# A change to a kernel

A Trainium2 kernel in Tile for eight cores. Each change is traced through the code before it is run; then its result is given, and at the end why.

## The inputs

From the reference program:

~~~python
kernel_name = 'mk_xattn_ffn_d1_seqx_r8_21a750'
~~~

The reference program's inputs, by name, type and shape, before any split over the cores:

~~~text
x: bfloat16 [16, 128, 256]
ctx_2048: bfloat16 [16, 128, 256]
L0_xattn_Wq: bfloat16 [256, 256]
L0_xattn_Wk: bfloat16 [64, 256]
L0_xattn_Wv: bfloat16 [64, 256]
L0_xattn_Wfc: bfloat16 [256, 256]
L0_xattn_bfc: bfloat16 [256]
L0_ffn_w_router: bfloat16 [256, 16]
L0_ffn_we1: bfloat16 [16, 256, 128]
L0_ffn_we3: bfloat16 [16, 256, 128]
L0_ffn_we2: bfloat16 [16, 128, 256]
L0_ffn_ws1: bfloat16 [256, 512]
L0_ffn_ws3: bfloat16 [256, 512]
L0_ffn_ws2: bfloat16 [512, 256]
~~~

## The kernel

This version passes the check below.

~~~python
from contextlib import ExitStack
from concourse import bass, libnrt, mybir
BF = mybir.dt.bfloat16
F32 = mybir.dt.float32
ACT = mybir.ActivationFunctionType
ALU = mybir.AluOpType
AX = mybir.AxisListType
ENG = mybir.EngineType
CORES = ("core_a", "core_b", "hbm")
D = 256
E = 16
SHIFT = 32.0
def input_shard_spec():
    return {
        "x": (CORES, None, None),
        "ctx_2048": (CORES, None, None),
    }
def kernel(tc, ins, outs):
    nc = tc.nc
    out = outs[0]
    with (
        tc.sbuf_pool(name="const", bufs=1) as cp,
        tc.sbuf_pool(name="work", bufs=2) as wp,
        tc.psum_pool(name="sm", bufs=2) as psm,
        tc.psum_pool(name="avp", bufs=1) as pav,
        tc.psum_pool(name="flp", bufs=1) as pfl,
        ExitStack() as late,
    ):
        early = ExitStack()
        pbig = early.enter_context(tc.psum_pool(name="big", bufs=2))
        ph = []
        redoing = []
        def ctile(shape, dt, name):
            return cp.tile(shape, dt, name=name)
        xt = ctile([128, 2, D], BF, "xt")
        ct = ctile([128, 2, D], BF, "ct")
        wq = ctile([128, 2, D], BF, "wq")
        wk = ctile([128, 128], BF, "wk")
        wv = ctile([128, 128], BF, "wv")
        wfc = ctile([128, 2, D], BF, "wfc")
        bfc = ctile([128, D], BF, "bfc")
        wr = ctile([128, 2, E], BF, "wr")
        we1 = ctile([128, E, 2, 128], BF, "we1")
        we3 = ctile([128, E, 2, 128], BF, "we3")
        we2 = ctile([128, E, D], BF, "we2")
        ws1 = ctile([128, 2, 512], BF, "ws1")
        ws3 = ctile([128, 2, 512], BF, "ws3")
        ws2 = ctile([128, 4, D], BF, "ws2")
        nc.sync.dma_start(out=xt[:, 0], in_=ins["x"][0])
        nc.sync.dma_start(out=wq[:], in_=ins["L0_xattn_Wq"][:].rearrange("(t p) d -> p t d", p=128))
        nc.sync.dma_start(out=ct[:, 0], in_=ins["ctx_2048"][0])
        nc.sync.dma_start(out=wk[:], in_=ins["L0_xattn_Wk"][:].rearrange("f (k j) -> k f j", k=2))
        nc.sync.dma_start(out=xt[:, 1], in_=ins["x"][1])
        nc.sync.dma_start(out=ct[:, 1], in_=ins["ctx_2048"][1])
        nc.sync.dma_start(out=wv[:], in_=ins["L0_xattn_Wv"][:].rearrange("f (k j) -> k f j", k=2))
        ident = ctile([128, 128], BF, "ident")
        mk4 = ctile([128, 4, 4], F32, "mk4")
        mask = ctile([128, 4], F32, "mask")
        shift = ctile([128, 1], F32, "shift")
        nhalf = ctile([128, 1], F32, "nhalf")
        dummy = ctile([1, 1], F32, "dummy")
        vaug = ctile([128, 2, 8, 9], BF, "vaug")
        def dma_weights():
            nc.sync.dma_start(out=wfc[:], in_=ins["L0_xattn_Wfc"][:].rearrange("(t p) d -> p t d", p=128))
            nc.sync.dma_start(out=bfc[:], in_=ins["L0_xattn_bfc"][:].unsqueeze(0).broadcast_to([128, D]))
            nc.sync.dma_start(out=wr[:], in_=ins["L0_ffn_w_router"][:].rearrange("(p t) e -> p t e", t=2))
            nc.sync.dma_start(out=ws1[:], in_=ins["L0_ffn_ws1"][:].rearrange("(p t) h -> p t h", t=2))
            nc.sync.dma_start(out=ws3[:], in_=ins["L0_ffn_ws3"][:].rearrange("(p t) h -> p t h", t=2))
            nc.sync.dma_start(out=ws2[:], in_=ins["L0_ffn_ws2"][:].rearrange("(t p) d -> p t d", p=128))
            for q in range(4):
                es = slice(4 * q, 4 * q + 4)
                nc.sync.dma_start(out=we1[:, es], in_=ins["L0_ffn_we1"][es].rearrange("e (p t) h -> p e t h", t=2))
                nc.sync.dma_start(out=we3[:, es], in_=ins["L0_ffn_we3"][es].rearrange("e (p t) h -> p e t h", t=2))
                nc.sync.dma_start(out=we2[:, es], in_=ins["L0_ffn_we2"][es].rearrange("e p d -> p e d"))
        dma_weights()
        def w(shape, dt, tag, bufs=2):
            return wp.tile(shape, dt, name=tag, tag=tag, bufs=bufs)
        def sm(shape, dt, name):
            if redoing:
                return ph[0].tile(shape, dt, name=name, tag="hp")
            return psm.tile(shape, dt, name=name, tag="sm")
        def avt(shape, dt, name):
            return pav.tile(shape, dt, name=name, tag="av")
        zt = ctile([128, 512], BF, "zt")
        scr = []
        def fill(n, cols=128):
            if not scr:
                scr.append(pfl.tile([128, 512], F32, name="fill", tag="fill"))
            for _ in range(n):
                nc.tensor.matmul(scr[0][:, 0:cols], lhsT=zt[:, 0:128], rhs=zt[:, 0:cols], start=True, stop=True)
        def bn(src):
            st = w([128, 6], F32, "st")
            nc.vector.bn_stats(st[:], src)
            return st
        def aggr(st):
            mv = w([128, 2], F32, "mv")
            nc.vector.bn_aggr(mv[:], st[:])
            return mv
        def rstd(mv):
            rs = w([128, 1], F32, "rs")
            nc.vector.tensor_scalar_add(rs[:], mv[:, 1:2], 1e-5)
            nc.gpsimd.tensor_tensor(out=rs[:], in0=rs[:], in1=nhalf[:], op=ALU.pow)
            return rs
        def sub_mean(src, mv):
            xc = w([128, D], BF, "xc")
            nc.vector.tensor_scalar(out=xc[:], in0=src, scalar1=mv[:, 0:1], scalar2=None, op0=ALU.subtract)
            return xc
        def center(src, st):
            mv = aggr(st)
            rs = rstd(mv)
            return sub_mean(src, mv), rs
        def diag(rs):
            dg = w([128, 128], BF, "dg")
            nc.vector.tensor_scalar(out=dg[:], in0=ident[:], scalar1=rs[:], scalar2=None, op0=ALU.mult)
            return dg
        def flat(t):
            return t[:].rearrange("p a b -> p (a b)")
        ctT = ctile([128, 2, 2, 128], BF, "ctT")
        wkT = ctile([128, 2, 8, 4, 8], BF, "wkT")
        wvT = ctile([128, 2, 64], BF, "wvT")
        wqT = ctile([128, 2, 2, 128], BF, "wqT")
        wfcT = ctile([128, 2, 2, 128], BF, "wfcT")
        kTm = ctile([128, 2, 2, 4, 128], BF, "kTm")
        qT = ctile([128, 2, 2, 128], BF, "qT")
        mask_b = mask[:].unsqueeze(2).broadcast_to([128, 4, 128])
        def ctx_T(b):
            ps = sm([128, 2, 128], BF, "ctps") if b == 0 else avt([128, 2, 128], BF, "ctps")
            for kt in range(2):
                nc.tensor.transpose(ps[:, kt], ct[:, b, kt * 128:(kt + 1) * 128], ident[:])
            nc.scalar.copy(ctT[:, b], ps[:])
        def wk_T():
            for kt in range(2):
                ps = avt([128, 2, 64], BF, "wkps") if kt == 0 else pbig.tile([128, 2, 64], BF, name="wkps", tag="big")
                nc.tensor.transpose(ps[:].rearrange("p k f -> p (k f)"), wk[:], ident[:])
                (nc.vector.tensor_copy, nc.scalar.copy)[kt](
                    wkT[:, kt], ps[:, kt].rearrange("p (g d) -> p g d", d=8).unsqueeze(2).broadcast_to([128, 8, 4, 8]))
        def wv_T():
            ps = sm([128, 2, 64], BF, "wvps")
            nc.tensor.transpose(ps[:].rearrange("p k f -> p (k f)"), wv[:], ident[:])
            nc.vector.tensor_copy(wvT[:], ps[:])
        wqps = {}
        def wq_T(ft):
            ps = pbig.tile([128, 2, 128], BF, name="wqps", tag="big") if ft == 0 else sm([128, 2, 128], BF, "wqps")
            for kt in range(2):
                nc.tensor.transpose(ps[:, kt], wq[:, ft, kt * 128:(kt + 1) * 128], ident[:])
            wqps[ft] = ps
        def wq_copy(ft):
            (nc.scalar.copy, nc.vector.tensor_copy)[ft](wqT[:, ft], wqps[ft][:])
        wfps = []
        def wfc_T():
            scr.clear()
            ps = pfl.tile([128, 4, 128], BF, name="wfps", tag="fill")
            for i in range(4):
                nc.tensor.transpose(ps[:, i], wfc[:, i % 2, (i // 2) * 128:(i // 2 + 1) * 128], ident[:])
            wfps.append(ps)
        def wfc_T_copy():
            nc.vector.tensor_copy(wfcT[:].rearrange("p a b c -> p (a b c)"), flat(wfps[0]))
        def v_proj(b):
            ps = sm([128, 64], F32, "vps")
            for kt in range(2):
                nc.tensor.matmul(ps[:], lhsT=ctT[:, b, kt], rhs=wvT[:, kt], start=kt == 0, stop=kt == 1)
            nc.vector.tensor_copy(vaug[:, b, :, 0:8], ps[:].rearrange("p (g d) -> p g d", d=8))
        def k_mm(ps, b, gs):
            for kt in range(2):
                nc.tensor.matmul(ps, lhsT=wkT[:, kt, gs * 4:(gs + 1) * 4].rearrange("p g r d -> p (g r d)"),
                                 rhs=ctT[:, b, kt], start=kt == 0, stop=kt == 1)
        kps0 = {}
        def k_proj0(gs):
            if gs == 0:
                for i in (1, 0):
                    kps0[-i] = pbig.tile([128, 128], F32, name="kps", tag="big")
                    k_mm(kps0[-i][:], 0, 0)
            else:
                kps0[gs] = avt([128, 128], F32, "kps")
                k_mm(kps0[gs][:], 0, gs)
        def k_mask_dve(gs, h0=0):
            n = 4 - h0
            nc.vector.tensor_tensor(out=kTm[:, 0, gs, h0:4], in0=kps0[-1 if h0 else gs][:].unsqueeze(1).broadcast_to([128, n, 128]),
                                    in1=mask[:, h0:4].unsqueeze(2).broadcast_to([128, n, 128]), op=ALU.mult)
        def k_mask_act(gs, hh):
            nc.scalar.activation(out=kTm[:, 0, gs, hh], in_=kps0[gs][:], func=ACT.Copy, scale=mask[:, hh:hh + 1])
        def k_proj1():
            ps = avt([128, 2, 128], F32, "kps1")
            for gs in range(2):
                k_mm(ps[:, gs], 1, gs)
            kt1 = w([128, 2, 128], BF, "kt1", bufs=1)
            nc.vector.tensor_copy(kt1[:], ps[:])
            for gs in range(2):
                nc.gpsimd.tensor_tensor(out=kTm[:, 1, gs], in0=kt1[:, gs].unsqueeze(1).broadcast_to([128, 4, 128]),
                                        in1=mask_b, op=ALU.mult)
        xnTs = {}
        def xn_T(b, xc, dg):
            ps = sm([128, 2, 128], F32, "xnps")
            for kt in range(2):
                nc.tensor.matmul(ps[:, kt], lhsT=xc[:, kt * 128:(kt + 1) * 128], rhs=dg[:], start=True, stop=True)
            xnT = w([128, 2, 128], BF, "xnT")
            nc.vector.tensor_copy(xnT[:], ps[:])
            xnTs[b] = xnT
        def q_mm(ps, b, gs):
            for kt in range(2):
                nc.tensor.matmul(ps, lhsT=wqT[:, gs, kt], rhs=xnTs[b][:, kt], start=kt == 0, stop=kt == 1)
        x0T = ctile([128, 2, 128], BF, "x0T")
        xc0T = ctile([128, 2, 128], BF, "xc0T")
        def x0_T():
            ps = sm([128, 2, 128], BF, "x0ps")
            for kt in range(2):
                nc.tensor.transpose(ps[:, kt], xt[:, 0, kt * 128:(kt + 1) * 128], ident[:])
            nc.scalar.copy(x0T[:], ps[:])
        def x0_center():
            ps = sm([128, 128], F32, "meanps")
            for kt in range(2):
                nc.tensor.matmul(ps[:], lhsT=mean256[:], rhs=x0T[:, kt], start=kt == 0, stop=kt == 1)
            nc.vector.tensor_tensor(out=xc0T[:], in0=x0T[:], in1=ps[:].unsqueeze(1).broadcast_to([128, 2, 128]),
                                    op=ALU.subtract)
        u0ps, u0s = {}, {}
        def u_mm(gs):
            u0ps[gs] = sm([128, 128], F32, "ups")
            for kt in range(2):
                nc.tensor.matmul(u0ps[gs][:], lhsT=xc0T[:, kt], rhs=wqT[:, gs, kt], start=kt == 0, stop=kt == 1)
        def u_copy(gs):
            u0s[gs] = w([128, 128], BF, "u0")
            nc.vector.tensor_copy(u0s[gs][:], u0ps[gs][:])
        def q_proj0(gs, ndg):
            ps = sm([128, 128], F32, "qps")
            nc.tensor.matmul(ps[:], lhsT=u0s[gs][:], rhs=ndg[:], start=True, stop=True)
            nc.vector.tensor_copy(qT[:, 0, gs], ps[:])
        def q_proj1():
            ps = sm([128, 2, 128], F32, "qps1")
            for gs in range(2):
                q_mm(ps[:, gs], 1, gs)
            for gs in range(2):
                nc.vector.tensor_copy(qT[:, 1, gs], ps[:, gs])
        exs = {}
        avs = {}
        def scores(b, c):
            gs, gp = divmod(c, 2)
            sc = pbig.tile([128, 2, 4, 128], F32, name="sc", tag="big")
            for hh in (2, 3, 0, 1):
                for j in range(2):
                    r = 32 * (gp * 2 + j)
                    nc.tensor.matmul(sc[:, j, hh], lhsT=kTm[r:r + 32, b, gs, hh], rhs=qT[r:r + 32, b, gs],
                                     start=True, stop=True)
            ex = w([128, 8, 128], BF, "ex", bufs=8)
            nc.scalar.activation(out=flat(ex), in_=sc[:].rearrange("p a b c -> p (a b c)"), func=ACT.Exp,
                                 scale=8 ** -0.5, bias=shift[:])
            exs[b, c] = ex
        def av(b, c):
            if b == 1:
                if c == 0:
                    t = sm([128, 32, 9], F32, "avB")
                    avs[b] = [t[:, 0:16], t[:, 16:32], t]
            elif c == 0:
                avs[b] = [avt([128, 16, 9], F32, "av")]
            elif c == 2:
                avs[b].append(sm([128, 16, 9], F32, "avB"))
            t, h0 = avs[b][c // 2], 8 * (c % 2)
            for j in range(2):
                for hh in range(4):
                    nc.tensor.matmul(t[:, h0 + j * 4 + hh], lhsT=exs[b, c][:, j * 4 + hh],
                                     rhs=vaug[:, b, c * 2 + j], start=True, stop=True)
        oTs = {}
        def attn_rec(b, part):
            nc.vector.reciprocal(recs[:, b, 16 * part:16 * part + 16], avs[b][part][:, :, 8])
        def attn_out(b, part):
            o = w([128, 16, 8], BF, f"o{part}")
            rec = recs[:, b, 16 * part:16 * part + 16]
            nc.vector.tensor_tensor(out=o[:], in0=avs[b][part][:, :, 0:8],
                                    in1=rec.unsqueeze(2).broadcast_to([128, 16, 8]), op=ALU.mult)
            os_[b, part] = o[:]
        def attn_rec_all(b):
            nc.vector.reciprocal(recs[:, b], avs[b][2][:, :, 8])
        def attn_out_all(b):
            o = w([128, 32, 8], BF, "oall")
            nc.vector.tensor_tensor(out=o[:], in0=avs[b][2][:, :, 0:8],
                                    in1=recs[:, b].unsqueeze(2).broadcast_to([128, 32, 8]), op=ALU.mult)
            for part in range(2):
                os_[b, part] = o[:, 16 * part:16 * part + 16]
        os_ = {}
        recs = ctile([128, 2, 32], F32, "recs")
        clamped = ctile([128, 2, 32], F32, "clamped")
        fine = ctile([128, 1], F32, "fine")
        fineb = ctile([128, 1], BF, "fineb")
        onec = ctile([128, 128], BF, "onec")
        mean256 = ctile([128, 128], BF, "mean256")
        flag = ctile([1, 1], mybir.dt.int32, "flag")
        def guard_a():
            nc.gpsimd.tensor_scalar(out=clamped[:], in0=recs[:], scalar1=1e-25, scalar2=1e30, op0=ALU.max, op1=ALU.min)
        def guard_b():
            nc.vector.scalar_tensor_tensor(out=clamped[:], in0=clamped[:], scalar=1.0, in1=recs[:], op0=ALU.mult,
                                           op1=ALU.is_equal, accum_out=fine[:])
            nc.gpsimd.tensor_copy(fineb[:], fine[:])
        def guard_c():
            ps = pfl.tile([128, 1], F32, name="flps", tag="fill")
            nc.tensor.matmul(ps[:], lhsT=onec[:], rhs=fineb[:], start=True, stop=True)
            nc.vector.tensor_scalar(out=flag[:], in0=ps[0:1], scalar1=8192.0, scalar2=None, op0=ALU.not_equal)
        ops_ = {}
        def attn_T(b, gs):
            ops_[b] = sm([128, 128], BF, "ops")
            nc.tensor.transpose(ops_[b][:], os_[b, gs].rearrange("p a b -> p (a b)"), ident[:])
        def oT_copy(b, gs):
            oTs[b, gs] = w([128, 128], BF, f"oT{gs}")
            nc.vector.tensor_copy(oTs[b, gs][:], ops_[b][:])
        xTs, cws, fpss = {}, {}, {}
        xs = [ctile([128, D], F32, f"x1{b}") for b in range(2)]
        def fc_pre(b):
            fps = (sm if redoing else avt)([128, D], F32, "fps")
            nc.tensor.matmul(fps[:], lhsT=ident[:], rhs=xt[:, b], start=True, stop=False)
            nc.tensor.matmul(fps[:], lhsT=ident[:], rhs=bfc[:], start=False, stop=False)
            fpss[b] = fps
        def fc(b, kt):
            nc.tensor.matmul(fpss[b][:], lhsT=oTs[b, kt][:], rhs=wfcT[:, kt].rearrange("p a b -> p (a b)"),
                             start=False, stop=kt == 1)
        def x1_copy(b):
            (nc.vector.tensor_copy if b == 0 else nc.scalar.copy)(xs[b][:], fpss[b][:])
        x2ps_ = {}
        def x2_T(b, xc, dg):
            ps = sm([128, 2, 128], F32, "x2ps")
            for kt in range(2):
                nc.tensor.matmul(ps[:, kt], lhsT=xc[:].rearrange("p (k t) -> p k t", t=2)[:, :, kt], rhs=dg[:],
                                 start=True, stop=True)
            x2ps_[b] = ps
        def xT_copy(b):
            xT = w([128, 2, 128], BF, "xT")
            nc.vector.tensor_copy(xT[:], x2ps_[b][:])
            xTs[b] = xT
        rt = {}
        cwp = [ctile([128, 128], BF, f"cwp{b}") for b in range(2)]
        lpss = {}
        def router_mm(b):
            lps = pfl.tile([128, E], F32, name="lps", tag="fill")
            for kt in range(2):
                nc.tensor.matmul(lps[:], lhsT=xTs[b][:, kt], rhs=wr[:, kt], start=kt == 0, stop=kt == 1)
            lpss[b] = lps
        def r_max(b):
            m8 = w([128, 8], F32, "m8")
            nc.vector.max(m8[:], lpss[b][:])
            rt[b, "m8"] = m8
        def r_th(b):
            nhm = w([128, 1], F32, "nhm")
            nc.vector.tensor_scalar_mul(nhm[:], rt[b, "m8"][:, 0:1], -0.5)
            th = w([128, E], F32, "th")
            nc.scalar.activation(out=th[:], in_=lpss[b][:], func=ACT.Tanh, scale=0.5, bias=nhm[:])
            nc.vector.memset(rt[b, "m8"][:, 4:8], 3e38)
            rt[b, "th"] = th
        def r_mr(b):
            mr = w([128, E], F32, "mr")
            nc.vector.match_replace(mr[:], rt[b, "m8"][:], lpss[b][:], -3e38)
            rt[b, "mr"] = mr
        def r_den(b):
            den = w([128, E], F32, "den")
            nc.vector.tensor_scalar(out=den[:], in0=rt[b, "th"][:], scalar1=-1.0, scalar2=1.0, op0=ALU.mult, op1=ALU.add)
            rt[b, "den"] = den
        def r_rcp(b):
            den = rt[b, "den"]
            nc.vector.reciprocal(den[:], den[:])
        def r_ew(b):
            ew = w([128, E], F32, "ew")
            nc.vector.scalar_tensor_tensor(out=ew[:], in0=rt[b, "th"][:], scalar=1.0, in1=rt[b, "den"][:], op0=ALU.add,
                                           op1=ALU.mult)
            rt[b, "ew"] = ew
        def r_es(b):
            es = w([128, E], F32, "es")
            ssum = w([128, 1], F32, "ssum")
            nc.vector.scalar_tensor_tensor(out=es[:], in0=rt[b, "mr"][:], scalar=-3e38, in1=rt[b, "ew"][:],
                                           op0=ALU.is_equal, op1=ALU.mult, accum_out=ssum[:])
            rt[b, "es"] = es, ssum
        def r_sr(b):
            ssum = rt[b, "es"][1]
            nc.vector.reciprocal(ssum[:], ssum[:])
        def r_cw(b):
            es, ssum = rt[b, "es"]
            cw = cwp[b]
            nc.vector.tensor_scalar(out=cw[:, 0:E], in0=es[:], scalar1=ssum[:], scalar2=0.8, op0=ALU.mult, op1=ALU.mult)
            cws[b] = cw
        def cw_bcast(b):
            ps = pfl.tile([128, 128], F32, name="cwps", tag="fill")
            nc.tensor.matmul(ps[:], lhsT=cws[b][:], rhs=ident[:], start=True, stop=True)
            cwps_[b] = ps
        cwps_ = {}
        def cw_send(b):
            ps = cwps_[b]
            cwT = w([E, 128], BF, "cwT")
            nc.scalar.copy(cwT[:], ps[0:E])
            dr = tc.dram_tile([E, 128], BF, name=f"cwd{b}")
            nc.sync.dma_start(out=dr[:], in_=cwT[:])
            cb = w([128, E, 128], BF, "cb")
            nc.sync.dma_start(out=cb[:], in_=dr[:].unsqueeze(0).broadcast_to([128, E, 128]))
            cbs[b] = cb
        gts, yps_, cbs = {}, {}, {}
        ys = [ctile([128, D], BF, f"y{b}") for b in range(2)]
        order = [(b, q) for b in range(2) for q in range(-1, 4)]
        sls = {}
        hps = {}
        def Hmm(i, v):
            b, q = order[i]
            hp = ph[0].tile([128, 4, 128], F32, name="hp", tag="hp")
            for u in range(4):
                for kt in range(2):
                    lw = (ws1, ws3)[v][:, kt, u * 128:(u + 1) * 128] if q < 0 else (we1, we3)[v][:, 4 * q + u, kt]
                    nc.tensor.matmul(hp[:, u], lhsT=lw, rhs=xTs[b][:, kt], start=kt == 0, stop=kt == 1)
            hps[i, v] = hp
        def Ha(i, v):
            b, q = order[i]
            t = w([128, 512], BF, ("sl", "h3")[v], bufs=4)
            nc.scalar.activation(out=t[:], in_=flat(hps[i, v]), func=(ACT.Silu, ACT.Copy)[v],
                                 scale=0.2 if v and q < 0 else 1.0)
            sls[i, v] = t
        def H(i):
            for v in range(2):
                Hmm(i, v)
                Ha(i, v)
        def G(i):
            sl, h3 = sls[i, 0], sls[i, 1]
            g1 = w([128, 4, 128], BF, "g1", bufs=10)
            nc.vector.tensor_tensor(out=flat(g1), in0=h3[:], in1=sl[:], op=ALU.mult)
            gts[i] = g1
        def M(i):
            b, q = order[i]
            g = w([128, 4, 128], BF, "g", bufs=8)
            nc.vector.tensor_tensor(out=g[:], in0=gts[i][:], in1=cbs[b][:, 4 * q:4 * q + 4], op=ALU.mult)
            gts[i] = g
        def GM(i):
            b, q = order[i]
            t = w([128, 4, 128], BF, "gm", bufs=1)
            nc.vector.tensor_tensor(out=t[:], in0=sls[i, 0][:].rearrange("p (a b) -> p a b", a=4),
                                    in1=cbs[b][:, 4 * q:4 * q + 4], op=ALU.mult)
            g = w([128, 4, 128], BF, "g", bufs=8)
            gts[i] = g
            return lambda: nc.vector.tensor_tensor(out=flat(g), in0=sls[i, 1][:], in1=flat(t), op=ALU.mult)
        def O(i):
            b, q = order[i]
            first, last = q < 0, q == 3
            if first:
                yps_[b] = (sm if redoing else (sm, avt)[b])([128, D], F32, "yps")
            for u in range(4):
                rw = ws2[:, u] if q < 0 else we2[:, 4 * q + u]
                nc.tensor.matmul(yps_[b][:], lhsT=gts[i][:, u], rhs=rw, start=first and u == 0,
                                 stop=last and u == 3)
        def Y(b):
            nc.vector.tensor_tensor(out=ys[b][:], in0=yps_[b][:], in1=xs[b][:], op=ALU.add)
        def attn_max(b):
            t = pfl.tile([128, 32, 9], F32, name="avm", tag="fill")
            avs[b] = [t[:, 0:16], t[:, 16:32]]
            for g in range(8):
                gs, r = g // 4, 32 * (g % 4)
                sc = sm([128, 4, 128], F32, "scm")
                nc.tensor.matmul(flat(sc), lhsT=qT[r:r + 32, b, gs], rhs=kTm[r:r + 32, b, gs].rearrange("p h k -> p (h k)"),
                                 start=True, stop=True)
                mx = w([128, 4], F32, "mx")
                nc.vector.tensor_reduce(out=mx[:], in_=sc[:], axis=AX.X, op=ALU.max)
                df = w([128, 4, 128], F32, "df")
                nc.vector.tensor_tensor(out=df[:], in0=sc[:], in1=mx[:].unsqueeze(2).broadcast_to([128, 4, 128]),
                                        op=ALU.subtract)
                exm = w([128, 4, 128], BF, "exm")
                nc.scalar.activation(out=flat(exm), in_=flat(df), func=ACT.Exp, scale=8 ** -0.5)
                pt = ph[0].tile([128, 4, 128], BF, name="pt", tag="hp")
                for hh in range(4):
                    nc.tensor.transpose(pt[:, hh], exm[:, hh], ident[:])
                exT = w([128, 4, 128], BF, "exT")
                nc.vector.tensor_copy(exT[:], pt[:])
                for hh in range(4):
                    nc.tensor.matmul(t[:, g * 4 + hh], lhsT=exT[:, hh], rhs=vaug[:, b, g], start=True, stop=True)
        def redo(b):
            redoing.append(b)
            attn_max(b)
            for gs in range(2):
                attn_rec(b, gs)
                attn_out(b, gs)
                attn_T(b, gs)
                oT_copy(b, gs)
            fc_pre(b)
            fc(b, 0)
            fc(b, 1)
            mv = w([128, 2], F32, "mv")
            nc.vector.bn_aggr(mv[:], bn(fpss[b][:])[:])
            rs = w([128, 1], F32, "rs")
            nc.vector.tensor_scalar_add(rs[:], mv[:, 1:2], 1e-5)
            nc.scalar.activation(out=rs[:], in_=rs[:], func=ACT.Sqrt)
            nc.vector.reciprocal(rs[:], rs[:])
            xc = w([128, D], BF, "xc")
            nc.vector.tensor_scalar(out=xc[:], in0=fpss[b][:], scalar1=mv[:, 0:1], scalar2=None, op0=ALU.subtract)
            x1_copy(b)
            x2_T(b, xc, diag(rs))
            xT_copy(b)
            router_mm(b)
            for f in (r_max, r_th, r_mr, r_den, r_rcp, r_ew, r_es, r_sr, r_cw):
                f(b)
            cb = w([128, E, 128], BF, "cb")
            for j in range(4):
                ps = sm([128, 4, 128], F32, "cbps")
                for u in range(4):
                    e = 4 * j + u
                    nc.tensor.matmul(ps[:, u], lhsT=cws[b][:, e:e + 1].broadcast_to([128, 128]), rhs=ident[:],
                                     start=True, stop=True)
                nc.scalar.copy(cb[:, 4 * j:4 * j + 4], ps[:])
            cbs[b] = cb
            for i in range(5 * b, 5 * b + 5):
                H(i)
                G(i)
                if order[i][1] >= 0:
                    M(i)
                O(i)
            Y(b)
            redoing.clear()
        with tc.manual_schedule(engines={ENG.PE, ENG.Activation, ENG.DVE, ENG.Pool}):
            nc.gpsimd.memset(ident[:], 0.0)
            nc.gpsimd.affine_select(out=ident[:], in_=ident[:], compare_op=ALU.not_equal, fill=1.0,
                                    base=0, pattern=[[-1, 128]], channel_multiplier=1)
            nc.gpsimd.memset(mk4[:], 1.0)
            nc.gpsimd.affine_select(out=mk4[:], in_=mk4[:], compare_op=ALU.is_ge, fill=0.0,
                                    base=0, pattern=[[-32, 4], [-8, 4]], channel_multiplier=1)
            nc.gpsimd.affine_select(out=mk4[:], in_=mk4[:], compare_op=ALU.is_ge, fill=0.0,
                                    base=7, pattern=[[32, 4], [8, 4]], channel_multiplier=-1)
            nc.vector.memset(dummy[:], 0.0)
            nc.vector.memset(zt[:], 0.0)
            fill(4, 512)
            nc.scalar.activation(out=dummy[:], in_=dummy[:], func=ACT.Exp)
            nc.vector.memset(nhalf[:], -0.5)
            nc.vector.memset(mean256[:], 2.0 ** -8)
            nc.vector.memset(shift[:], -SHIFT)
            nc.gpsimd.memset(onec[:], 1.0)
            nc.vector.memset(vaug[:], 1.0)
            for b in range(2):
                nc.gpsimd.memset(cwp[b][:], 0.0)
            nc.vector.tensor_reduce(out=mask[:], in_=mk4[:].rearrange("p g h -> p h g"), axis=AX.X, op=ALU.add)
            rs0 = rstd(aggr(bn(xt[:, 0])))
            x0_T()
            fill(2)
            wq_T(0)
            wq_copy(0)
            ctx_T(0)
            x0_center()
            wk_T()
            dg0 = diag(rs0)
            fill(3)
            u_mm(0)
            u_copy(0)
            k_proj0(0)
            k_mask_dve(0, 2)
            q_proj0(0, dg0)
            wq_T(1)
            k_mask_act(0, 0)
            k_mask_act(0, 1)
            wq_copy(1)
            ctx_T(1)
            fill(6)
            st1 = bn(xt[:, 1])
            scores(0, 0)
            u_mm(1)
            mv1 = aggr(st1)
            k_proj0(1)
            u_copy(1)
            scores(0, 1)
            rs1 = rstd(mv1)
            k_mask_dve(1)
            fill(2)
            q_proj0(1, dg0)
            xc1 = sub_mean(xt[:, 1], mv1)
            dg1 = diag(rs1)
            wv_T()
            wfc_T()
            k_proj1()
            scores(0, 2)
            xn_T(1, xc1, dg1)
            v_proj(0)
            wfc_T_copy()
            scores(0, 3)
            q_proj1()
            v_proj(1)
            av(0, 0)
            av(0, 1)
            fill(2)
            attn_rec(0, 0)
            attn_out(0, 0)
            scores(1, 0)
            av(0, 2)
            av(0, 3)
            attn_rec(0, 1)
            attn_T(0, 0)
            oT_copy(0, 0)
            attn_out(0, 1)
            scores(1, 1)
            fill(1)
            fc_pre(0)
            fill(1)
            fc(0, 0)
            attn_T(0, 1)
            oT_copy(0, 1)
            scores(1, 2)
            fill(1)
            fc(0, 1)
            st = bn(fpss[0][:])
            mv = aggr(st)
            rs = rstd(mv)
            xc = sub_mean(fpss[0][:], mv)
            x1_copy(0)
            fill(2)
            av(1, 0)
            scores(1, 3)
            nc.scalar.activation(out=dummy[:], in_=dummy[:], func=ACT.Silu)
            av(1, 1)
            fill(7)
            av(1, 2)
            dg = diag(rs)
            x2_T(0, xc, dg)
            xT_copy(0)
            fc_pre(1)
            fill(1)
            av(1, 3)
            attn_rec_all(1)
            router_mm(0)
            r_max(0)
            attn_out_all(1)
            r_th(0)
            early.close()
            ph.append(late.enter_context(tc.psum_pool(name="hpool", bufs=4)))
            H(0)
            r_den(0)
            attn_T(1, 0)
            oT_copy(1, 0)
            attn_T(1, 1)
            oT_copy(1, 1)
            r_rcp(0)
            r_mr(0)
            r_ew(0)
            Hmm(1, 0)
            Ha(1, 0)
            fc(1, 0)
            fc(1, 1)
            r_es(0)
            st = bn(fpss[1][:])
            r_sr(0)
            Hmm(1, 1)
            Ha(1, 1)
            mv = aggr(st)
            r_cw(0)
            rs = rstd(mv)
            xc = sub_mean(fpss[1][:], mv)
            Hmm(2, 0)
            Ha(2, 0)
            cw_bcast(0)
            cw_send(0)
            x1_copy(1)
            G(0)
            Hmm(2, 1)
            Ha(2, 1)
            dg = diag(rs)
            Hmm(3, 0)
            Ha(3, 0)
            x2_T(1, xc, dg)
            G(1)
            xT_copy(1)
            O(0)
            guard_a()
            G(2)
            Hmm(3, 1)
            Ha(3, 1)
            router_mm(1)
            r_max(1)
            r_th(1)
            r_den(1)
            r_rcp(1)
            r_mr(1)
            r_ew(1)
            G(3)
            r_es(1)
            r_sr(1)
            r_cw(1)
            guard_b()
            H(4)
            Hmm(5, 0)
            Ha(5, 0)
            Hmm(5, 1)
            cw_bcast(1)
            cw_send(1)
            Ha(5, 1)
            G(4)
            H(6)
            G(5)
            M(1)
            Hmm(7, 0)
            Ha(7, 0)
            O(5)
            O(1)
            guard_c()
            Hmm(7, 1)
            Ha(7, 1)
            M(2)
            G(6)
            O(2)
            H(8)
            M(3)
            G(7)
            M(4)
            rv = nc.values_load(flag[0:1, 0:1], engines=[ENG.PE, ENG.Activation, ENG.DVE], min_val=0, max_val=1)
            O(3)
            G(8)
            M(6)
            with tc.If(rv == 0, preferred_fallthrough_block=True) as cond:
                M(7)
                H(9)
                O(4)
                M(8)
                finish = GM(9)
                Y(0)
                O(6)
                finish()
                O(7)
                O(8)
                O(9)
                Y(1)
            with cond.Else():
                for b in range(2):
                    redo(b)
        everys = [ctile([128, 8, D], BF, f"every{b}") for b in range(2)]
        ov = out[:].rearrange("(r b) p d -> b p r d", b=2)
        with tc.collective(replica_groups=[list(range(8))], shared_outs=[everys[0][:], everys[1][:]], sems=2) as cc:
            for b in range(2):
                for arm in tc.SwitchCoreId([ENG.Pool, ENG.SP], n=128):
                    me = arm.logical % 8
                    base = arm.logical - me
                    phys = [libnrt.logical_to_physical_core_id(base + r, arm.node_id_4, trn_type="TRN2")
                            for r in range(8)]
                    masks = [libnrt.get_dma_mask_from_physical(p, phys[0]) for p in phys]
                    if me == 0:
                        cc.wait_entry_barrier(synchronizes=[everys[b][:]])
                        cc.wait_inc(cc.sems[b], sum(bin(m).count("1") for m in masks[1:]), acquire=[everys[b][:]])
                        nc.sync.dma_start(out=ov[b][:, 1:8], in_=everys[b][:, 1:8])
                        nc.sync.dma_start(out=ov[b][:, 0], in_=ys[b][:])
                    else:
                        dst = libnrt.PhysicalAddress.from_phys(phys[0], node_id=arm.node_id_4)
                        cc.remote_dma(everys[b][:, me], ys[b][:], remote_sem=cc.sems[b], pid=dst.pnc,
                                      routing_id=dst.rid, dma_engine_mask=masks[me])
~~~

## The check

Each version is built for the chip and then run in the instruction-level simulator with its race detector on. The run must end, and the outputs must be finite and agree with the reference within bounds. A version can fail by a data race, a semaphore race, a deadlock, NaN or inf, wrong values, a read of memory that it has not written, or a refusal by the build. The simulator fills memory that was never written with NaN and refuses most reads of bytes that still belong to an earlier tile. Tile gives a tile its slot at its first write; tiles of one tag take their slots in the order in which the code first writes them, while other ready work may be reordered; a deadlock over slots is found when the kernel is built. The race detector takes semaphore waits and drains, with what follows from them, as order. Queue order serves between TensorE's matmuls and transposes, except in the row-tile case below; on another engine it does not order a compute instruction's write after an earlier compute instruction's read, whatever the distance. It also counts as data races, when nothing orders them, two engines on one PSUM bank and 32-partition quadrant, reads included; two matmuls from different row tiles of one tiling mode into one bank and quadrant; and two Pool instructions in which different Q7 cores both read or both write the same 16 partitions, the cores being counted from each operand's start partition. A wait on an engine's compute instruction covers its earlier compute instructions. Most reads of SBUF or PSUM bytes last written under another tensor's name are refused, padding included.

## Change 1, to the kernel above

~~~diff
--- before.py
+++ after.py
@@ -98,8 +98,7 @@
             return mv
         def rstd(mv):
             rs = w([128, 1], F32, "rs")
-            nc.vector.tensor_scalar_add(rs[:], mv[:, 1:2], 1e-5)
-            nc.gpsimd.tensor_tensor(out=rs[:], in0=rs[:], in1=nhalf[:], op=ALU.pow)
+            nc.gpsimd.tensor_scalar(out=rs[:], in0=mv[:, 1:2], scalar1=1e-5, scalar2=-0.5, op0=ALU.add, op1=ALU.pow)
             return rs
         def sub_mean(src, mv):
             xc = w([128, D], BF, "xc")
@@ -574,20 +573,18 @@
             attn_out(0, 0)
             scores(1, 0)
             av(0, 2)
+            fill(1)
             av(0, 3)
             attn_rec(0, 1)
             attn_T(0, 0)
             oT_copy(0, 0)
             attn_out(0, 1)
             scores(1, 1)
-            fill(1)
             fc_pre(0)
-            fill(1)
             fc(0, 0)
             attn_T(0, 1)
             oT_copy(0, 1)
             scores(1, 2)
-            fill(1)
             fc(0, 1)
             st = bn(fpss[0][:])
             mv = aggr(st)
~~~

### Trace

1. The diff by hunk.
 - `rstd`: the VectorE `tensor_scalar_add` into `rs` and the Pool `tensor_tensor` with `nhalf` become one Pool `tensor_scalar`, in0 `mv[:, 1:2]` (F32 [128,1], SBUF tag "mv", bufs 2), out `rs` (tag "rs", bufs 2), immediates 1e-5 and -0.5, ops add then pow.
 - Schedule: `fill(1)` is added between `av(0, 2)` and `av(0, 3)`; three `fill(1)` calls are removed, around `fc_pre(0)` and before `fc(0, 1)`. These touch the pool `pfl`, tag "fill", bufs 1, and the Python list `scr`.

2. Operand legality of the Pool instruction. Both operands are SBUF, so the rule in the Trainium skill's PSUM page that GpSimd cannot touch PSUM is kept. `guard_a` already issues `nc.gpsimd.tensor_scalar` with two immediates and two ops, and the old line ran `ALU.pow` on Pool. Each form is therefore in use; only the combination add+pow with an immediate exponent is new. Shapes are [128,1] against [128,1], F32.

3. Value. Old: rs = (var + 1e-5) pow nhalf, with nhalf memset to -0.5. New: (var + 1e-5) pow -0.5. op0 takes scalar1 and op1 takes scalar2, as in `r_cw` and `r_den` (th*-1+1). No operand is reversed, so base and exponent keep their places. Variance is not negative, so the base is at least about 1e-5 and the result at most about 316.

4. Does the Pool read of `mv` get its order? `nc.vector.bn_aggr(mv[:], st[:])` writes on DVE; Pool now reads `mv` across engines. Tile tracks the tile's RAW and emits the wait. `sub_mean` reads `mv[:, 0:1]` on DVE as well, which is read beside read, with no hazard in SBUF.

5. Slots of "mv" with bufs 2. First writes in order: rs0's mv (slot 0), mv1 (slot 1), batch 0's x1 mv (slot 0), batch 1's mv (slot 1), then the redo arms. The third write needs the release of rs0's mv, whose sole reader is now the Pool instruction in `rs0 = rstd(...)`, early in the list. That Pool instruction waits only for bn_aggr of `xt[:, 0]` and earlier Pool work: memsets, affine_selects and the `cwp` memsets, none of which waits on later DVE work. No cycle forms. "rs" slots: rs0 read by `diag(rs0)`, rs1 by `diag(rs1)`, the third write coming after both. Its release waits on DVE reads that precede it.

6. Can Pool's queue be held at rs1? Program order on Pool: rs0, rs1, then the two `k_proj1` multiplies, the third rs, and so on. rs1 follows `mv1 = aggr(st1)` on DVE, and `k_mask_dve(1)` does not wait on Pool. `xc1` needs only mv1. `diag(rs1)` waits on Pool; Pool waits on mv1 alone. The order agrees.

7. `nhalf`: it keeps its `nc.vector.memset(nhalf[:], -0.5)` and loses its reader. A written, unread const tile has nothing to wait on it. `redo` has its own Sqrt path and does not call `rstd`.

8. `scr` state at the moved fill. `wfc_T()` does `scr.clear()` and takes a "fill" slot as `wfps`; `wfc_T_copy()` reads it. The first `fill` afterwards allocates a new tile: that is `fill(2)` after `av(0, 1)`, unchanged. So `fill(1)` after `av(0, 2)` uses the existing `scr[0]`, whose slot is held until its last accessor. The later `fill(2)`, `fill(7)` and `fill(1)` before `av(1, 3)` remain, so the last accessor is unchanged and `router_mm(0)` takes the slot after it.

9. Does the moved fill disturb accumulation? `av(0, 2)` writes the "avB" tile in psm with start=True, stop=True; the fill writes the pfl bank. Two live tiles do not share a bank, so `first_mm` of the fill clears only pfl's bits. In `fc_pre(0)` start=True, then start=False, the group runs in the "av" bank; removing fills between pieces removes only foreign-bank matmuls. Fill's matmuls use lhsT `zt[:, 0:128]`, full 128 rows, written early by memset.

10. Removed waits. Do the three removed fills carry an order that others used? `scr[0]` has no reader on another engine, so no other engine waits on these matmuls. `fc_pre(0)` takes avt after `attn_out(0, 0)` releases the earlier "av" tile; that wait is Tile's. `scores(1, 1)` row-tile matmuls go into pbig banks. With the fill gone, `fc_pre` follows them directly but writes the "av" bank, with full 128 rows. After `scores(1, 2)`, `fc(0, 1)` likewise writes "av". The row-tile pair in one bank (j=0 and j=1) lands in `sc[:, j]`, 4×128 fp32 = 2 KiB apart, separate banks, unaffected.

11. Pool core race: the new instruction reads and writes at start partition 0, so each core has its own 16 partitions, as do its neighbours.

12. Forecast: the riskiest access is Pool's read of `mv[:, 1:2]`, closed by Tile's wait on `bn_aggr(mv[:], st[:])`. Left is whether the builder takes add+pow with immediates, which the Trainium skill does not say. A pass is expected.

Verdict before the run: it passes the check (chance of passing: 88 in 100).

### Result

The version was refused by the build.

~~~text
AssertionError: tensor_scalar on nc.gpsimd: op0=add and op1=pow must each be one of bypass, add, subtract, mult, max, min, is_equal, is_gt, is_ge, is_le, is_lt, the Pool engine's TENSOR_SCALAR op set (neuron-cc: NCC_IXCG966 "Instruction engine check failed (Pool)"; a bit-vector op pair is a Vector-engine-only form there, NCC_IBIR766). not_equal and the bit-vector ops run on nc.vector.tensor_scalar; divide, pow, mod and abs_max on neither engine's tensor_scalar
~~~

## Trying a fix

The message refuses a `tensor_scalar` on `nc.gpsimd` with op0=add and op1=pow: Pool's TENSOR_SCALAR set holds add, not pow. Change 1 put exactly that pair into `rstd`, which is first built at `rs0 = rstd(aggr(bn(xt[:, 0])))`. The old line ran pow through Pool's `tensor_tensor` with `nhalf`, a different instruction, so its acceptance says nothing about `tensor_scalar`. The other Pool `tensor_scalar`, in `guard_a`, uses max and min, both in the set. The message rules pow out of VectorE's `tensor_scalar` too, so moving the fused form there is no cure. The repair supplies pow in the accepted `tensor_tensor` form. The add stays on Pool as a `tensor_scalar` of its own, so `rstd` still has no VectorE instruction, as the change intended, and `nhalf` gets its reader back.

~~~diff
--- before.py
+++ after.py
@@ -99,5 +99,6 @@
         def rstd(mv):
             rs = w([128, 1], F32, "rs")
-            nc.gpsimd.tensor_scalar(out=rs[:], in0=mv[:, 1:2], scalar1=1e-5, scalar2=-0.5, op0=ALU.add, op1=ALU.pow)
+            nc.gpsimd.tensor_scalar(out=rs[:], in0=mv[:, 1:2], scalar1=1e-5, scalar2=None, op0=ALU.add)
+            nc.gpsimd.tensor_tensor(out=rs[:], in0=rs[:], in1=nhalf[:], op=ALU.pow)
             return rs
         def sub_mean(src, mv):
~~~

Add alone is in the listed set, and the pow line is the one that passed before. New is a Pool write of `rs` read by the next Pool instruction: Tile emits the wait for this RAW, and both start at partition 0, so each Q7 core meets only its own 16 partitions. The third `rs` write waits on Pool for `diag(rs0)`, whose own Pool input is earlier, so no cycle forms. The remaining risks are `scalar2=None` on Pool and a fault in the moved fills; both look small. Chance of passing: 92 in 100.

The patched version passed the check.

The run confirms that Pool takes the add alone, with `scalar2=None`, and that the split chain builds and passes together with the moved and removed `fill(1)` calls; the patched version was not run on a chip. The patch cures the fault. It gives up the single fused instruction and the unread `nhalf`, but keeps the add off VectorE. No other place needs mending.

## Why change 1 failed

The deciding rule comes from the message: the set of ops that a `tensor_scalar` may carry on Pool belongs to that instruction, and both ops must lie in it. Before the change the code kept to this: the add was VectorE's `tensor_scalar_add`, and the power was a Pool `tensor_tensor` that took its exponent from the tile `nhalf`. The refusal comes at the build, so values, slots and semaphores play no part.

On a chip. The build refuses this version, so no program exists and nothing reaches a chip.

The trace in hindsight. Step 2 went wrong. It inferred legality from two different instructions: "`guard_a` already issues `nc.gpsimd.tensor_scalar` with two immediates and two ops, and the old line ran `ALU.pow` on Pool." In the kernel before the change the one `ALU.pow` is in the `tensor_tensor`, and a whole constant tile, `nhalf`, was held only to feed its exponent, a hint that the immediate form might not be available. Step 12 did name the open point, but gave it little weight. The patched version keeps `nhalf` for that reason.

Step 9 also slips: it speaks of "removing fills between pieces" of the `fc_pre(0)` accumulation group. Two of the removed fills do stand there, before `fc(0, 0)` and `fc(0, 1)`, but one stands before `fc_pre(0)`, outside the group. Its conclusion is unaffected, since `fill` writes another bank.

To carry over. When a change puts an op, alone or fused with another, into a `tensor_scalar`, check each op against the set allowed for that instruction on that engine; `pow` accepted in a Pool `tensor_tensor` says nothing about `tensor_scalar`, which takes it on neither Pool nor VectorE.
